# A change to a kernel

A Trainium2 kernel in raw Bass. Each change is traced through the code before it is run; then its result is given, and at the end why.

## The inputs

From the reference program:

~~~python
kernel_name = 'mk_hybrid_d1_jaxref_r8_df8f7e'
~~~

The reference program's inputs, by name, type and shape:

~~~text
L0_attn_a_hidden_state: float32 [4, 512, 128]
L0_attn_a_Wq: float32 [128, 32]
L0_attn_a_bq: float32 [32]
L0_attn_a_Wk: float32 [128, 32]
L0_attn_a_bk: float32 [32]
L0_attn_a_Wv: float32 [128, 32]
L0_attn_a_bv: float32 [32]
L0_attn_a_Wg: float32 [128, 32]
L0_attn_a_bg: float32 [32]
L0_attn_a_Wo: float32 [32, 128]
L0_attn_a_bo: float32 [128]
L0_attn_b_in_proj_w: float32 [128, 512]
L0_attn_b_conv_w: float32 [256, 4]
L0_attn_b_conv_b: float32 [256]
L0_attn_b_x_proj_w: float32 [256, 40]
L0_attn_b_dt_proj_w: float32 [8, 256]
L0_attn_b_dt_proj_b: float32 [256]
L0_attn_b_A_log: float32 [256, 16]
L0_attn_b_D_skip: float32 [256]
L0_attn_b_out_proj_w: float32 [256, 128]
L0_ffn_Wqkv: float32 [6, 128, 3072]
L0_ffn_q_scale: float32 [6, 64]
L0_ffn_k_scale: float32 [6, 64]
L0_ffn_Wo: float32 [6, 1024, 128]
L0_ffn_ln_g: float32 [6, 128]
L0_ffn_ln_b: float32 [6, 128]
L0_ffn_W1: float32 [6, 128, 682]
L0_ffn_b1: float32 [6, 682]
L0_ffn_W2: float32 [6, 341, 128]
L0_ffn_b2: float32 [6, 128]
~~~

## The kernel

This version passes the check below. Parts that the changes do not touch are left out, as marked.

~~~python
import numpy as np
import concourse.bass as bass
from concourse import mybir
from contextlib import ExitStack
F32 = mybir.dt.float32
F32R = mybir.dt.float32r
BF16 = mybir.dt.bfloat16
I32 = mybir.dt.int32
ALU = mybir.AluOpType
ACT = mybir.ActivationFunctionType
AX = mybir.AxisListType
P = 128
B, T, D = 4, 512, 128
EPS = 1e-5
DEPTH, HEADS, DH, WIN = 6, 16, 64, 32
# ... lines 16 to 20 left out
TILES = T // P
# ... lines 22 to 27 left out
PHASE = DEPTH * B
# ... lines 29 to 38 left out
SHIFT = 2 * (CONV - 1)
# ... lines 40 to 46 left out
def wait(eng, sem, value):
    if isinstance(value, int) and value <= 0:
        return
    eng.wait_ge(sem, value)
def build(nc, a):
    ctx = ExitStack()
    with ctx:
        def sb(name, shape, dt=F32):
            return ctx.enter_context(nc.sbuf_tensor(name, shape, dt))
        def sem(name):
            return ctx.enter_context(nc.semaphore(name))
        xm = sb("x_main", [P, B, T])
        xpad = sb("x_ffn", [P, B, SHIFT + T])
        xf = xpad[:, :, SHIFT - 1:]
        ident = sb("ident", [P, P])
        center = sb("center", [P, P])
        mean = sb("mean", [P, P])
        onehot = sb("onehot", [P, 2, P], BF16)
        maskrow = sb("maskrow", [P, CH], BF16)
        eps_t = sb("eps_t", [P, 1])
        rsq_3kk = sb("rsq_3kk", [P, 2 * HEADS])
        CONSTS = ((ident, "ident"), (center, "center"), (mean, "mean"), (onehot, "onehot"), (maskrow, "maskrow"))
        ln_xc = sb("ln_xc", [P, T])
        hidden = sb("hidden", [P, 3, T])
        gelu = sb("gelu", [P, 2, T])
        ln_sq = hidden[:, 1, :]
# ... lines 73 to 78 stand in the diff
        s_ps = [psum[:, 4, :], psum[:, 5, :]]
        o_ps = [psum[:, 6, :], psum[:, 7, :]]
        consts = sem("consts")
        rot_in = sem("rot_in")
        zeroed = sem("zeroed")
        x_in = sem("x_in")
        x_tr = sem("x_tr")
        x_ready = sem("x_ready")
        lnc_mm, lnx_ev, lnv_mm, lnstd_done, ln_rs, ln_diag_done, ln_spread = (
            sem(n) for n in ("lnc_mm", "lnx_ev", "lnv_mm", "lnstd_done", "ln_rs", "ln_diag_done", "ln_spread"))
        out_tr, out_ev, out_st = sem("out_tr"), sem("out_ev"), sem("out_st")
        added = sem("added")
        wqkv_hi = sb("wqkv_hi", [P, 2, 3 * INNER], F32R)
        wqkv_lo = sb("wqkv_lo", [P, 2, 3 * INNER], F32R)
        wqkv_staged = sb("wqkv_staged", [P, 1, WQ])
        live = {}
        live["wo"] = sb("wo", [P, HP, D])
# ... lines 96 to 112 left out
            m["sq"] = fsb("squares", [P, 2, CH])
# ... lines 114 to 148 left out
            gb["sq"] = fsb("gla_state_q", [P, RING, T])
# ... lines 150 to 187 left out
        gs = {n: sem("g_" + n) for n in (
            "in", "zero", "proj_mm", "proj_ev", "spread_sel", "gather_sel", "vb_mm", "kv", "st", "sq", "sum_mm", "o_ev",
            "out_mm")}
        ms = {n: sem("m_" + n) for n in (
# ... lines 192 to 194 left out
        S = {n: sem(n) for n in (
            "xs_hi", "xs_lo", "wstaged", "whi_done", "wconv", "qkv_mm", "sq_done", "m_done", "red_done",
            "seed", "newton", "add_done", "rot_done", "v_ev", "vp0", "vp1", "vp2", "vp3", "pn_done", "oT_ev", "qkT_mm",
            "qkT_ev", "s_mm", "max_done", "sub_done", "den_sum", "exp1_done", "exp0_done", "den_done", "pT_mm", "pT_ev",
# ... lines 199 to 205 stand in the diff
            if c == 0:
                nc.tensor.wait_ge(S["xs_lo"], cnt(it, 1, u, 1))
# ... lines 208 to 216 left out
            nc.tensor.matmul(proj_ps[c % 2], xh, wh, start=True, stop=False)
            nc.tensor.matmul(proj_ps[c % 2], xh, wl, start=False, stop=False)
            nc.tensor.matmul(proj_ps[c % 2], xl, wh, start=False, stop=True).then_inc(S["qkv_mm"], 1)
# ... lines 220 to 302 left out
        def pe_center(e, out=o_ps[0]):
            nc.tensor.wait_ge(S["d1_ev"], cnt(e, 1, TILES))
            nc.tensor.matmul(out, center[:, :], xf[:, e % B, 0:T], start=True, stop=True).then_inc(S["d2_mm"], 1)
        def pe_var(e, out=o_ps[1]):
            nc.tensor.wait_ge(S["xc_ev"], 2 * (e + 1))
            nc.tensor.matmul(out, mean[:, :], ln_sq[:, :], start=True, stop=True).then_inc(S["d3_mm"], 1)
# ... lines 309 to 345 left out
        def pe_norm_center(b, out):
            nc.tensor.wait_ge(x_ready, 2 * B + b + 1)
            wait(nc.tensor, ln_done[2], b)
# ... lines 349 to 355 stand in the diff
                two, three = layer + (j + (u + 2) // TILES) // B, layer + (j + (u + 3) // TILES) // B
                added_ = cnt(it, 1, u)
                proj, nxt, prev = ahead or u + 2 < TILES, ahead or u + 1 < TILES, mlp or u > 0
# ... lines 359 to 365 stand in the diff
                    pe_wo(it, u - 1)
                if nxt:
# ... lines 368 to 371 left out
                    pe_center(it - 1)
                if mlp and u in (1, 2):
# ... lines 374 to 382 stand in the diff
                    pe_norm_center(0, proj_ps[0])
                if proj:
# ... lines 385 to 391 left out
                if norm and u == 2:
                    pe_norm_var(0, proj_ps[1])
# ... lines 394 to 396 left out
                if ahead or u + 3 < TILES:
# ... lines 398 to 428 left out
        def act_square(it, u, c):
            nc.scalar.wait_ge(S["qkv_mm"], cnt(it, NCH, u, c + 1))
            wait(nc.scalar, S["red_done"], cnt(it, QKC, u, c - 1))
            nc.scalar.activation(m["sq"][:, c % 2, :], proj_ps[c % 2], ACT.Square).then_inc(S["sq_done"], 1)
        def act_v(it, u, c):
# ... lines 434 to 437 left out
            nc.scalar.activation(
                m["v"][:, u % 2, :, 256 * c:256 * c + 256].rearrange("p a (i e) -> p i a e", e=DH),
                proj_ps[c % 2].rearrange("p (i a e) -> p i a e", a=2, e=DH), ACT.Copy).then_inc(S["v_ev"], 1)
# ... lines 441 to 456 left out
        def act_probs_t(it, u):
            for g in range(2):
                nc.scalar.wait_ge(S["pT_mm"], cnt(it, 2, u, g + 1))
                wait(nc.scalar, S["o_mm"], cnt(it, 2, u - 1, 2))
                nc.scalar.activation(m["pt"][:, 4 * g:4 * g + 4, :], tr_ps[g].rearrange("p (i q) -> p i q", i=4),
                                     ACT.Copy).then_inc(S["pT_ev"], 1)
        def act_exp_odd(it, u):
# ... lines 464 to 466 left out
            for hp in range(HP):
                last = nc.scalar.activation(m["p"][:, hp, 1, :], s_ps[1][:, 2 * WIN * hp:2 * WIN * (hp + 1)], ACT.Exp,
                                            bias=m["mx"][:, 1, hp:hp + 1],
                                            accum_out=m["den"][:, 1, hp:hp + 1])
            last.then_inc(S["exp1_done"], 1)
        def act_exp_even(it, u):
            nc.scalar.wait_ge(S["sub_done"], cnt(it, 1, u, 1))
            nc.scalar.activation(m["p"][:, :, 0, :], m["p"][:, :, 0, :], ACT.Exp)\
                .then_inc(S["exp0_done"], 1)
        def act_center(e, src=o_ps[0]):
            nc.scalar.wait_ge(S["d2_mm"], e + 1)
            wait(nc.scalar, S["xn1"], e)
            nc.scalar.activation(ln_xc[:, :], src, ACT.Copy).then_inc(S["xc_ev"], 1)
            wait(nc.scalar, S["d5_mm"], e)
# ... lines 481 to 494 stand in the diff
            nc.scalar.activation(ln_rstd[:, :], src, ACT.Ln, bias=eps_t[:, :]).then_inc(S["logv_done"], 1)
            nc.scalar.wait_ge(S["logv_done"], e + 1)
            nc.scalar.activation(ln_rstd[:, :], ln_rstd[:, :], ACT.Exp, scale=-0.5).then_inc(S["rstd_done"], 1)
        def act_gelu(e, j, src=o_ps[1]):
# ... lines 499 to 506 left out
            nc.scalar.activation(m["gl"][:n, j % 2, :], src[:n, :], ACT.Gelu,
                                 bias=m["vec"][:n, 5 + j:6 + j]).then_inc(S["gelu_done"], 1)
        def act_xs(it, u):
# ... lines 510 to 512 left out
            nc.scalar.activation(m["xh"][:, u % 2, :], xf[:, b, t * P:(t + 1) * P], ACT.Copy).then_inc(S["xs_hi"], 1)
        def act_weights(it):
            k = it + B
            nc.scalar.wait_ge(S["wstaged"], (k + 1) * 16)
            nc.scalar.activation(m["wh"][:, (k // 4) % 2, bass.ds((k % 4) * WQ, WQ)], m["wst"][:, 0, :], ACT.Copy)\
                .then_inc(S["whi_done"], 1)
        def act_body(layer, j, mlp, ahead, more, norm=False):
            it = layer * B + j
            for u in range(TILES):
# ... lines 522 to 529 stand in the diff
                    act_square(it, u + 2, 2)
                if nxt:
                    act_qk_t(it, u + 1, (2, 3))
                if proj:
                    act_square(it, u + 2, 3)
                if mlp and u == 0:
                    act_center(it - 1)
# ... lines 537 to 542 stand in the diff
                    act_rstd(it - 1)
                if u == 0 and more:
                    act_weights(it)
                if mlp and u == 2:
                    act_gelu(it - 1, 2)
                if mlp and u in (1, 2):
                    nc.scalar.preload_act_table_set("natural_log_exp_and_others")
                if proj:
                    act_v(it, u + 2, 1)
                if ahead or u + 3 < TILES:
                    act_square(it, u + 3, 0)
                if norm and u == 2:
                    act_norm_square(0, proj_ps[0])
# ... lines 556 to 563 stand in the diff
        def act_ffn(first):
            last = first + PHASE - 1
            act_xs(first, 0)
# ... lines 567 to 575 left out
            nc.scalar.preload_act_table_set("natural_log_exp_and_others")
# ... lines 577 to 594 left out
        V = nc.vector
# ... lines 596 to 619 left out
        def dve_rnorm(it, u):
            n = [0]
            def link(ins):
                n[0] += 1
                ins.then_inc(S["seed"], 1)
                if n[0] < SEED:
                    V.wait_ge(S["seed"], cnt(it, SEED, u, n[0]))
            ss, hs, y, t_ = m["ss"][:, :], m["hs"][:, :], m["ny"][:, :], m["nt"][:, :]
            V.wait_ge(S["red_done"], cnt(it, QKC, u, QKC))
            wait(V, S["newton"], cnt(it, STEPS, u))
# ... lines 630 to 646 left out
        def dve_den(it, u):
            V.wait_ge(S["exp0_done"], cnt(it, 1, u, 1))
            wait(V, S["den_done"], cnt(it, 1, u))
            V.tensor_reduce(m["den"][:, 0, :], m["p"][:, :, 0, :], AX.X, ALU.add).then_inc(S["den_sum"], 1)
# ... lines 651 to 656 left out
        def dve_wo(it, u, src=o_ps[0]):
# ... lines 658 to 661 left out
            V.tensor_tensor(high, src[64:128, 0:P], high, ALU.add).then_inc(S["d1_ev"], 1)
        def dve_norm(e):
# ... lines 664 to 669 left out
            V.tensor_scalar(m["xn"][:, :], m["xn"][:, :], m["vec"][:, 1:2], None, ALU.add).then_inc(S["xn2"], 1)
        def dve_hidden(e, j, src=o_ps[0]):
# ... lines 672 to 674 left out
            V.scalar_tensor_tensor(m["h"][:n, j, :], src[:n, :], m["vec"][:n, 2 + j:3 + j], m["gl"][:n, j % 2, :],
                                   ALU.add, ALU.mult).then_inc(S["hidden_done" if j == 2 else "h_done"], 1)
        def dve_down(e, src=o_ps[0]):
            V.wait_ge(S["d5_mm"], e + 1)
            V.wait_ge(S["d1_ev"], cnt(e, 1, TILES))
            for rows, x in stream(e % B):
                last_ = V.scalar_tensor_tensor(x, src[rows, :], m["vec"][rows, 8:9], x, ALU.add, ALU.add)
            last_.then_inc(S["stream"], 1)
        def dve_sum(b):
            V.wait_ge(S["stream"], PHASE + b + 1)
# ... lines 685 to 694 stand in the diff
                proj, nxt, prev = ahead or u + 2 < TILES, ahead or u + 1 < TILES, mlp or u > 0
# ... lines 696 to 703 stand in the diff
                    dve_wo(it, u - 1)
                if proj:
                    dve_rotate(layer, j, u + 2, (2, 3))
# ... lines 707 to 713 left out
                    dve_rnorm(it, u + 2)
                if mlp and u == 2:
# ... lines 716 to 725 stand in the diff
                    dve_tables(layer + 1, 0)
                if u == 2 and ahead and j == B - 1:
                    dve_tables(layer + 1, 1)
        def dve_weights(it):
# ... lines 730 to 733 left out
            V.tensor_scalar(hi, m["wst"][:, 0, :], 1.0, None, ALU.mult).then_inc(S["whi_done"], 1)
# ... lines 735 to 737 left out
        def dve_ffn(first):
            last, layer = first + PHASE - 1, first // B
# ... lines 740 to 760 left out
        G = nc.gpsimd
        def pool_newton(it, u):
            n = [0]
            def link(ins):
                n[0] += 1
                ins.then_inc(S["newton"], 1)
                G.wait_ge(S["newton"], cnt(it, STEPS, u, n[0]))
            y, t_ = m["ny"][:, :], m["nt"][:, :]
            G.wait_ge(S["seed"], cnt(it, SEED, u, SEED))
            wait(G, S["rot_done"], cnt(it, QKC, u - 1))
# ... lines 771 to 774 left out
        def pool_probs(it, u):
            G.wait_ge(S["den_done"], cnt(it, 1, u, 1))
            for par in range(2):
                p = m["p"][:, :, par, :]
                G.tensor_tensor(p, p, m["rden"][:, u % 2, par, :].unsqueeze(2).to_broadcast([P, HP, 2 * WIN]), ALU.mult).then_inc(S["pn_done"], 1)
        def pool_xs(it, u):
            t, b = u % TILES, (it + u // TILES) % B
            G.wait_ge(S["xs_hi"], cnt(it, 1, u, 1))
            G.tensor_tensor(m["xl"][:, u % 2, :], xf[:, b, t * P:(t + 1) * P], m["xh"][:, u % 2, :].bitcast(F32),
                            ALU.subtract).then_inc(S["xs_lo"], 1)
        def pool_weights(it):
            k = it + B
            at = bass.ds((k % 4) * WQ, WQ)
            G.wait_ge(S["whi_done"], k + 1)
            G.tensor_tensor(m["wl"][:, (k // 4) % 2, at], m["wst"][:, 0, :], m["wh"][:, (k // 4) % 2, at].bitcast(F32),
                            ALU.subtract).then_inc(S["wconv"], 1)
        def pool_rotate(it, u, norm, xs):
            qk = m["qk"][:, u % 2, :]
            wait(G, S["qkT_mm"], cnt(it, 4, u - 1))
            for c in range(QKC):
                G.wait_ge(S["m_done"], cnt(it, QKC, u, c + 1))
# ... lines 796 to 798 left out
                G.tensor_tensor(qk[:, c * CH:(c + 1) * CH].rearrange(half, a=2, e=DH // 2), cos, sin[:, :, ::-1, :], ALU.add)\
                    .then_inc(S["add_done"], 1)
                if norm and c == 0:
# ... lines 802 to 805 left out
            for c in range(QKC):
                G.wait_ge(S["add_done"], cnt(it, QKC, u, c + 1))
# ... lines 808 to 820 stand in the diff
            layer = first // B
            G.wait_ge(zeroed, 3)
# ... lines 823 to 827 left out
            for j in range(B):
                pool_body(layer, j, True, True)
            for l in range(layer + 1, layer + DEPTH - 1):
# ... lines 831 to 837 stand in the diff
            SP.wait_ge(S["v_ev"], cnt(it, 2, u, 2))
            wait(SP, S["o_mm"], (it * TILES + (u - 2)) * 2)
# ... lines 840 to 849 left out
        def sp_weights(k):
            wait(SP, S["wconv"], k)
            SP.dma_start(m["wst"][:, 0, :], a["Wqkv"][(k // 4) % DEPTH, :, bass.ds((k % 4) * WQ, WQ)])\
# ... lines 853 to 861 left out
        def sp_w1(layer):
            wait(SP, S["d4_mm"], 3 * B * layer)
            SP.dma_start(m["w1"][:, :], a["W1"][layer % DEPTH, :, :]).then_inc(S["w1_in"], 16)
# ... lines 865 to 919 left out
        def act_ln(stage):
            n = LN_ORDER[stage] * B
            for b in range(B):
# ... lines 923 to 927 left out
                else:
                    nc.scalar.activation(xf[:, b, 1:1 + T], psum[:, b, :], ACT.Copy).then_inc(lnx_ev, 1)
# ... lines 930 to 936 left out
        def dve_ln(stage):
            n = LN_ORDER[stage] * B
            def scale(b):
                V.wait_ge(ln_spread, n + b + 1)
                if stage % 2:
                    for rows, x in stream(b):
                        last = V.tensor_tensor(x, x, psum[rows, B + b, :], ALU.mult)
                    last.then_inc(ln_done[stage], 1)
                else:
                    V.tensor_tensor(xf[:, b, 1:1 + T], xf[:, b, 1:1 + T], psum[:, B + b, :], ALU.mult)\
                        .then_inc(ln_done[stage], 1)
            for b in range(B):
# ... lines 949 to 953 left out
                V.scalar_tensor_tensor(gelu[:, b % 2, :].rearrange("p (t q) -> p t q", t=TILES),
                                       ident[:, :].unsqueeze(1).to_broadcast([P, TILES, P]), float(P),
                                       ln_cols[:, 1, b, :].unsqueeze(2).to_broadcast([P, TILES, P]),
                                       ALU.mult, ALU.mult).then_inc(ln_diag_done, 1)
            scale(B - 2)
            scale(B - 1)
        def dve_add(stage):
            V.wait_ge(S["stream"], B + PHASE * stage)
# ... lines 962 to 969 left out
        def pe_gla():
            nc.tensor.wait_ge(gs["in"], 16 * len(GLA_IN))
            nc.tensor.wait_ge(ln_done[0], B)
# ... lines 973 to 981 left out
            def gather(v, r):
                nc.tensor.wait_ge(gs["sq"], v + 1)
# ... lines 984 to 1002 left out
            nc.tensor.matmul(s_ps[0], gb["zero"][:, :], gb["v"][:, :], start=False, stop=True).then_inc(gs["sum_mm"], 1)
# ... lines 1004 to 1009 left out
        def act_gla():
            nc.scalar.wait_ge(gs["in"], 16 * len(GLA_IN))
            banks = [proj_ps[0], proj_ps[1], tr_ps[0], tr_ps[1]]
            for j, (dst, func) in enumerate((("q", ACT.Identity), ("k", ACT.Sigmoid), ("g", ACT.Sigmoid),
                                             ("v", ACT.Identity))):
                nc.scalar.wait_ge(gs["proj_mm"], j + 1)
                nc.scalar.activation(gb[dst][:, :], banks[j], func, bias=gb["b"][:, j:j + 1]).then_inc(gs["proj_ev"], 1)
            def select(v, r, first=False):
                if not first:
                    nc.scalar.wait_ge(gs["vb_mm"], v - (RING - 1))
                nc.scalar.activation(gb["spread"][:, r, :, :],
                                     ident[:, :].rearrange("p (b v) -> p b v", v=GK)[:, :, bass.ds(v, 1)]
                                     .to_broadcast([P, B, GK]), ACT.Copy).then_inc(gs["spread_sel"], 1)
# ... lines 1023 to 1033 left out
            nc.scalar.activation(gb["o"][:, :], s_ps[0], ACT.Copy).then_inc(gs["o_ev"], 1)
        def dve_gla():
            V.memset(gb["zero"][:, :], 0.0).then_inc(gs["zero"], 1)
            V.wait_ge(gs["proj_ev"], 4)
            def one(v, r, first=False):
# ... lines 1039 to 1041 left out
                V.tensor_tensor(gla_kv[r], proj_ps[r % 2], gb["k"][:, :], ALU.mult).then_inc(gs["kv"], 1)
                V.wait_ge(gs["kv"], v + 1)
                if not first:
                    V.wait_ge(gs["sq"], v - (RING - 1))
# ... lines 1046 to 1056 left out
        def pool_gla():
            G.wait_ge(gs["proj_ev"], 4)
            def one(v, r, first=False):
                G.wait_ge(gs["st"], v + 1)
                if not first:
                    G.wait_ge(gs["sum_mm"], v - (RING - 1))
                G.tensor_tensor(gb["sq"][:, r, :], gb["st"][:, r, :], gb["q"][:, :], ALU.mult).then_inc(gs["sq"], 1)
# ... lines 1064 to 1071 left out
        front = (psum[:, 6, :], psum[:, 7, :])
# ... lines 1073 to 1076 left out
        def sp_mamba(sp):
            sp.wait_ge(S["qkT_mm"], cnt(PHASE, 4, 0))
            sp.wait_ge(S["rot_done"], cnt(PHASE, QKC, 0))
            sp.dma_start(mb["taps"][:], a["mb_taps"].to_broadcast([P, CONV, DIN])).then_inc(ms["in"], 16)
# ... lines 1081 to 1084 left out
        T_ = nc.tensor
        def mb_conv(b, j, taps):
            if 0 in taps:
                T_.wait_ge(ms["zero"], b + 1)
                T_.wait_ge(ln_done[2], b + 1)
            if 0 in taps and b > 0:
                T_.wait_ge(ms["delta"], 2 * b)
                if j == 1 and b > 1:
                    T_.wait_ge(x_ready, 3 * B + b - 1)
# ... lines 1094 to 1098 left out
        def mb_gate(b, j):
            T_.wait_ge(ms["u_ev"], 2 * b + j + 1)
            T_.matmul(front[j], mb["win"][:, DIN + P * j:DIN + P * j + P], xf[:, b, 1:1 + T], start=True, stop=True)\
                .then_inc(ms["z_mm"], 1)
        def mb_x_proj(b):
            T_.wait_ge(ms["u_ev"], 2 * b + 2)
            T_.wait_ge(ms["z_ev"], 2 * b + 1)
# ... lines 1106 to 1108 left out
        def mb_dt_proj(b, j):
            T_.wait_ge(ms["low"], b + 1)
            if j == 0:
                T_.wait_ge(ms["z_ev"], 2 * b + 2)
            else:
                T_.wait_ge(ms["rest"], b + 1)
            T_.matmul(dt_ps[j], mb["dtw"][:, P * j:P * j + P], mb["xdt"][:, :], start=True, stop=True)\
                .then_inc(ms["dt_mm"], 1)
        def mb_spread(s):
            b, n = divmod(s, NST)
            if n == 0:
                T_.wait_ge(ms["lo"], b + 1)
            if s >= 2:
                T_.wait_ge(ms["h"], 2 * s - 2)
            T_.matmul(mb_b[s % 2], mb["bc"][:, n, :], mb["parts"][:, b % 2, :], start=True, stop=True)\
                .then_inc(ms["b_mm"], 1)
            wait(T_, ms["c_ev"], s)
            T_.matmul(mb_c, mb["bc"][:, NST + n, :], mb["parts"][:, b % 2, :], start=True, stop=True)\
                .then_inc(ms["c_mm"], 1)
        def mb_skip(b):
            wait(T_, ms["yo"], 2 * b)
            for j in range(2):
                last = T_.matmul(mb_y[j], mb["skip"][:, j, :], mb["u"][:, j, :], start=True, stop=False)
            last.then_inc(ms["skip_mm"], 1)
        def mb_state_sum(s, j):
            T_.wait_ge(ms["hc"], 2 * s + j + 1)
            T_.matmul(mb_y[j], ident[:, :], mb["hc"][:, s % 2, j, :], start=False, stop=(s % NST == NST - 1))\
                .then_inc(ms["y_mm"], 1)
        def mb_out(b):
            T_.wait_ge(ms["yo"], 2 * b + 2)
            T_.wait_ge(ms["delta"], 2 * min(b + 2, B))
            for j in range(2):
                last = T_.matmul(out_ps, mb["wout"][:, j, :], mb["yo"][:, j, :], start=(j == 0), stop=(j == 1))
# ... lines 1142 to 1159 stand in the diff
            pe_tail_up(e, 1)
            mb_x_proj(0)
            pe_tail_up(e, 2)
# ... lines 1163 to 1168 stand in the diff
                b, n = divmod(s, NST)
                if n == 1:
                    mb_skip(b)
# ... lines 1172 to 1179 left out
                if b + 1 < B:
                    if n == 0 and b == 0:
                        T_.wait_ge(ms["delta"], 2)
# ... lines 1183 to 1197 stand in the diff
                        mb_gate(b + 1, 1)
                    if n == 6:
                        mb_x_proj(b + 1)
                    if n == 7:
                        mb_dt_proj(b + 1, 0)
                        mb_dt_proj(b + 1, 1)
            mb_state_sum(STEPS_M - 1, 0)
            mb_state_sum(STEPS_M - 1, 1)
            mb_out(B - 1)
        A_ = nc.scalar
        def mb_silu(b):
            A_.wait_ge(ms["conv_mm"], 2 * b + 2)
            wait(A_, ms["skip_mm"], b)
            wait(A_, ms["du"], 2 * b)
            for j in range(2):
                A_.activation(mb["u"][:, j, :], front[j], ACT.Silu, bias=mb["cols"][:, j, 0:1]).then_inc(ms["u_ev"], 1)
            wait(A_, ms["yo"], 2 * (b - 1))
            for j in range(2):
                A_.wait_ge(ms["z_mm"], 2 * b + j + 1)
                A_.activation(mb["zs"][:, b % 2, j, :], front[j], ACT.Silu).then_inc(ms["z_ev"], 1)
        def mb_first_part(b):
            A_.wait_ge(ms["xd_mm"], b + 1)
            wait(A_, ms["dt_mm"], 2 * b)
            A_.activation(mb["xdt"][:, :], front[0][0:RANK, :], ACT.Copy).then_inc(ms["low"], 1)
            wait(A_, ms["c_mm"], NST * (b - 1))
            A_.activation(mb["parts"][:, b % 2, :], front[0], ACT.Copy).then_inc(ms["hi"], 1)
        def mb_middle_part(b):
            A_.wait_ge(ms["rest"], b + 1)
            A_.activation(mb["parts"][64:P, b % 2, :], mb["rest"][64:P, :], ACT.Copy).then_inc(ms["mid"], 1)
        def mb_dt_exp(b, j):
            A_.wait_ge(ms["dt_mm"], 2 * b + j + 1)
            A_.activation(mb["rl"][:, j, :], dt_ps[j], ACT.Relu, bias=mb["b2"][:, j:j + 1]).then_inc(ms["relu"], 1)
            A_.activation(mb["ab"][:, j, :], dt_ps[j], ACT.Abs, bias=mb["b2"][:, j:j + 1]).then_inc(ms["abs"], 1)
            A_.wait_ge(ms["abs"], 2 * b + j + 1)
            wait(A_, ms["poly"], 2 * QUADS * b)
            A_.activation(mb["e"][:, j, :], mb["ab"][:, j, :], ACT.Exp, scale=-1.0).then_inc(ms["exp"], 1)
        def mb_quad(b, i, j):
            A_.wait_ge(ms["exp"], 2 * b + j + 1)
            if i > 0:
                A_.wait_ge(ms["poly"], 2 * QUADS * b + 2 * (i - 1) + j + 1)
            A_.activation(dt_ps[j], mb["e"][:, j, :], ACT.Square, bias=mb["quad"][:, i:i + 1]).then_inc(ms["quad"], 1)
        def mb_relu_back(b, j):
            A_.wait_ge(ms["relu"], 2 * b + j + 1)
            A_.wait_ge(ms["poly"], 2 * QUADS * b + 2 * (QUADS - 1) + j + 1)
            A_.activation(dt_ps[j], mb["rl"][:, j, :], ACT.Copy).then_inc(ms["quad"], 1)
        def mb_decay(s):
            b, n = divmod(s, NST)
            for j in range(2):
                if n == 0:
                    A_.wait_ge(ms["delta"], 2 * b + j + 1)
                if s >= 2:
                    A_.wait_ge(ms["h"], 2 * s + j - 3)
                A_.activation(mb["da"][:, s % 2, j, :], mb["dl"][:, b % 2, j, :], ACT.Exp,
                              scale=mb["a"][:, j, n:n + 1]).then_inc(ms["da"], 1)
            A_.wait_ge(ms["c_mm"], s + 1)
            wait(A_, ms["hc"], 2 * (s - 1))
# ... lines 1254 to 1262 stand in the diff
            mb_silu(0)
            act_gelu(e, 0, tail_ps[0][1])
# ... lines 1265 to 1267 left out
            A_.wait_ge(ms["cols"], 2 + QUADS)
            mb_middle_part(0)
            for j in range(2):
                mb_dt_exp(0, j)
# ... lines 1272 to 1277 stand in the diff
                b, n = divmod(s, NST)
                mb_decay(s)
# ... lines 1280 to 1286 stand in the diff
                    if n == 7:
                        mb_first_part(b + 1)
                    if n == 8:
                        mb_middle_part(b + 1)
                    if n == 9:
# ... lines 1292 to 1302 left out
        def dve_mamba():
            e = PHASE - 1
# ... lines 1305 to 1311 stand in the diff
            V.wait_ge(ms["a1"], 1)
            V.tensor_scalar(mb["a"][:, :, :], mb["a"][:, :, :], -1.0, None, ALU.mult).then_inc(ms["cols"], 1)
            def rest_part(b):
                V.wait_ge(ms["hi"], b + 1)
                V.tensor_tensor(mb["rest"][64:P, :], front[0][64:P, :], mb["parts"][64:P, b % 2, :], ALU.subtract)\
# ... lines 1317 to 1321 left out
            def poly(b, i, j):
# ... lines 1323 to 1325 left out
                V.scalar_tensor_tensor(mb["pl"][:, j, :], dt_ps[j], LOG1P_QUADS[i][1], mb["pl" if i else "e"][:, j, :],
                                       ALU.add, ALU.mult).then_inc(ms["poly"], 1)
            def delta(b, j):
# ... lines 1329 to 1331 left out
                V.scalar_tensor_tensor(mb["dl"][:, b % 2, j, :], mb["pl"][:, j, :], LOG1P_LEAD, dt_ps[j],
                                       ALU.mult, ALU.add).then_inc(ms["delta"], 1)
            def inputs(s):
                b, n = divmod(s, NST)
                V.wait_ge(ms["b_mm"], s + 1)
                for j in range(2):
# ... lines 1338 to 1341 left out
                    V.tensor_tensor(bu_ps[s % 2][j], mb_b[s % 2], mb["du"][:, b % 2, j, :], ALU.mult).then_inc(ms["bu"], 1)
            def scan(s):
                for j in range(2):
# ... lines 1345 to 1347 left out
                    V.tensor_tensor_scan(mb["h"][:, s % 2, j, :], mb["da"][:, s % 2, j, :], bu_ps[s % 2][j], 0.0,
                                         ALU.mult, ALU.add).then_inc(ms["h"], 1)
            def gated(b):
                V.wait_ge(ms["z_ev"], 2 * b + 2)
                wait(V, ms["out_mm"], b)
                for j in range(2):
                    V.wait_ge(ms["y_mm"], 2 * NST * b + 2 * (NST - 1) + j + 1)
                    V.tensor_tensor(mb["yo"][:, j, :], mb_y[j], mb["zs"][:, b % 2, j, :], ALU.mult).then_inc(ms["yo"], 1)
            def residual(b):
                V.wait_ge(ms["out_mm"], b + 1)
                V.tensor_tensor(xm[:, b, :], xm[:, b, :], out_ps, ALU.add).then_inc(x_ready, 1)
# ... lines 1359 to 1361 left out
            dve_hidden(e, 2, tail_ps[2][0])
            last_part(0)
# ... lines 1364 to 1369 stand in the diff
                delta(0, j)
            for s in range(STEPS_M):
                b, n = divmod(s, NST)
                inputs(s)
                if b + 1 < B and n == 7:
                    rest_part(b + 1)
                if b + 1 < B and n == 8:
# ... lines 1377 to 1383 stand in the diff
                    residual(b - 1)
                if b + 1 < B and n in (10, 11, 12, 13):
# ... lines 1386 to 1389 left out
                    delta(b + 1, 1)
            gated(B - 1)
# ... lines 1392 to 1397 stand in the diff
            for j in range(2):
                G.tensor_tensor(mb["skip"][:, j, :], ident[:, :], mb["cols"][:, j, 2:3].to_broadcast([P, P]), ALU.mult)\
                    .then_inc(ms["weights"], 1)
            def du(b, j):
                G.wait_ge(ms["delta"], 2 * b + j + 1)
# ... lines 1403 to 1408 stand in the diff
                b, n = divmod(s, NST)
                G.wait_ge(ms["c_ev"], s + 1)
                for j in range(2):
                    G.wait_ge(ms["h"], 2 * s + j + 1)
# ... lines 1413 to 1418 stand in the diff
        block = ctx.enter_context(nc.Block())
        xin = a["x"].rearrange("b (t p) c -> p (b t) c", p=P)
# ... lines 1421 to 1463 left out
        def _(act):
# ... lines 1465 to 1471 left out
            act.wait_ge(ln_done[3], B)
            act_ffn(PHASE)
            for g in range(B):
                act.wait_ge(out_tr, g + 1)
                nc.scalar.activation(xrows[:, 4 * g:4 * g + 4, :], tr_ps[g % 2].rearrange("p (i c) -> p i c", i=4),
                                     ACT.Copy).then_inc(out_ev, 1)
        def dve_ffn_start(n, stage):
            V.memset(m["kt"][:, :, 0:WIN], 0.0).then_inc(zeroed, 1)
            V.wait_ge(rot_in, 16)
            V.wait_ge(ln_done[stage], B)
            V.wait_ge(zeroed, 3 + n)
        @block.vector
        def _(dve):
            V.memset(xpad[:, :, 0:SHIFT], 0.0).then_inc(zeroed, 1)
            V.memset(eps_t[:, :], EPS).then_inc(zeroed, 1)
# ... lines 1487 to 1510 left out
def constants():
# ... lines 1512 to 1517 left out
    scale = np.power(base[None, :], power[:, None]).astype(np.float32)
# ... lines 1519 to 1597 left out
~~~

## The check

Each version is built for the chip and then run in the instruction-level simulator with its race detector on. The run must end, and the outputs must be finite and agree with the reference within bounds. A version can fail by a data race, a semaphore race, a deadlock, NaN or inf, wrong values, a read of memory that it has not written, or a refusal by the build. The simulator fills memory that was never written with NaN and refuses most reads of bytes that still belong to an earlier tile.

## Change 1, to the kernel above

~~~diff
--- before.py
+++ after.py
@@ -73,6 +73,7 @@
         ln_rstd = gelu[:, 1, :]
         ln_cols = sb("ln_cols", [P, 2, B, TILES])
         norm_sq = sb("norm_sq", [P, T])
+        norm_cols = sb("norm_cols", [P, 3, TILES])
         psum = ctx.enter_context(nc.psum_tensor("psum", [P, 8, CH], F32))
         proj_ps = [psum[:, 0, :], psum[:, 1, :]]
         tr_ps = [psum[:, 2, :], psum[:, 3, :]]
@@ -199,7 +200,8 @@
             "o_mm", "wo_in", "w1_in", "w2_in", "vec_in", "qks_in", "rots_done", "d1_mm", "d1_ev",
             "d2_mm", "xc_ev", "d3_mm", "logv_done", "rstd_done", "xn1", "xn2", "d4_mm",
             "gelu_done", "h_done", "hidden_done", "d5_mm", "stream")}
-        N = {n: sem("norm_" + n) for n in ("center_mm", "sq", "var_mm", "log", "rs")}
+        N = {n: sem("norm_" + n) for n in (
+            "center_mm", "sq", "centered", "var_mm", "var", "log", "seed", "newton", "diag", "spread_mm")}
         ln_done = [sem("ln0_done"), S["stream"], sem("ln2_done"), sem("ln3_done")]
         vp_sem = [S["vp0"], S["vp1"], S["vp2"], S["vp3"]]
         def pe_proj(it, u, c, layer):
@@ -349,7 +351,12 @@
             nc.tensor.matmul(out, center[:, :], xm[:, b, :], start=True, stop=True).then_inc(N["center_mm"], 1)
         def pe_norm_var(b, out):
             nc.tensor.wait_ge(N["sq"], b + 1)
-            nc.tensor.matmul(out, mean[:, :], norm_sq[:, :], start=True, stop=True).then_inc(N["var_mm"], 1)
+            for t in range(TILES):
+                last = nc.tensor.matmul(out[:, t:t + 1], norm_sq[:, t * P:(t + 1) * P], mean[:, 0:1], start=True, stop=True)
+            last.then_inc(N["var_mm"], 1)
+        def pe_norm_spread(b, out):
+            nc.tensor.wait_ge(N["diag"], b + 1)
+            nc.tensor.matmul(out, mean[:, :], norm_sq[:, :], start=True, stop=True).then_inc(N["spread_mm"], 1)
         def pe_body(layer, j, mlp, ahead, norm=False):
             it = layer * B + j
             for u in range(TILES):
@@ -359,7 +366,7 @@
                 if nxt:
                     pe_qk_t(it, u + 1, prev, (0, 1))
                 if norm and u == 3:
-                    pe_norm_center(1, proj_ps[0])
+                    pe_norm_spread(0, proj_ps[1])
                 if proj:
                     pe_proj(it, u + 2, 2, two)
                 if prev:
@@ -374,9 +381,9 @@
                     pe_up(it - 1, u - 1, added_)
                 if mlp and u == 3:
                     pe_down(it - 1, added_)
+                if norm and u == 3:
+                    pe_norm_center(1, proj_ps[0])
                 pe_probs_t(it, u, nxt)
-                if norm and u == 3:
-                    pe_norm_var(1, proj_ps[1])
                 if nxt:
                     pe_scores(it, u + 1, 0)
                 if norm and u == 2:
@@ -481,14 +488,16 @@
             nc.scalar.activation(ln_sq[:, :], src, ACT.Square).then_inc(S["xc_ev"], 1)
         def act_norm_square(b, src):
             nc.scalar.wait_ge(N["center_mm"], b + 1)
-            wait(nc.scalar, N["var_mm"], b)
+            wait(nc.scalar, N["spread_mm"], b)
             nc.scalar.activation(norm_sq[:, :], src, ACT.Square).then_inc(N["sq"], 1)
-        def act_norm_rstd(b, src):
+            nc.scalar.activation(xf[:, b, 1:1 + T], src, ACT.Copy).then_inc(N["centered"], 1)
+        def act_norm_seed(b, src):
             nc.scalar.wait_ge(N["var_mm"], b + 1)
-            rs = xf[:, b, 1:1 + T]
-            nc.scalar.activation(rs, src, ACT.Ln, bias=eps_t[:, :]).then_inc(N["log"], 1)
+            wait(nc.scalar, N["diag"], b)
+            nc.scalar.activation(norm_cols[:, 0, :], src[:, 0:TILES], ACT.Identity, bias=eps_t[:, :]).then_inc(N["var"], 1)
+            nc.scalar.activation(norm_cols[:, 1, :], src[:, 0:TILES], ACT.Ln, bias=eps_t[:, :]).then_inc(N["log"], 1)
             nc.scalar.wait_ge(N["log"], b + 1)
-            nc.scalar.activation(rs, rs, ACT.Exp, scale=-0.5).then_inc(N["rs"], 1)
+            nc.scalar.activation(norm_cols[:, 1, :], norm_cols[:, 1, :], ACT.Exp, scale=-0.5).then_inc(N["seed"], 1)
         def act_rstd(e, src=o_ps[1]):
             nc.scalar.wait_ge(S["d3_mm"], e + 1)
             wait(nc.scalar, S["hidden_done"], e)
@@ -522,8 +531,6 @@
                 proj, nxt = ahead or u + 2 < TILES, ahead or u + 1 < TILES
                 if ahead or u + 3 < TILES:
                     act_xs(it, u + 3)
-                if norm and u == 3:
-                    act_norm_square(1, proj_ps[0])
                 if nxt:
                     act_qk_t(it, u + 1, (0, 1))
                 if proj:
@@ -537,6 +544,8 @@
                 if mlp and u in (1, 2):
                     act_gelu(it - 1, u - 1)
                 act_probs_t(it, u)
+                if norm and u == 3:
+                    act_norm_square(1, proj_ps[0])
                 if proj:
                     act_v(it, u + 2, 0)
                 if mlp and u == 0:
@@ -556,8 +565,8 @@
                 if nxt:
                     act_exp_odd(it, u + 1)
                     act_exp_even(it, u + 1)
-                if norm and u >= 2:
-                    act_norm_rstd(u - 2, proj_ps[1])
+                if norm and u == 2:
+                    act_norm_seed(0, proj_ps[1])
                 act_out_t(it, u)
                 if ahead or u + 3 < TILES:
                     act_square(it, u + 3, 1)
@@ -685,10 +694,11 @@
             for rows, x in stream(b):
                 last = V.tensor_tensor(xm[rows, b, :], xm[rows, b, :], x, ALU.add)
             last.then_inc(x_ready, 1)
-        def dve_norm_scale(b, src):
-            V.wait_ge(N["rs"], b + 1)
+        def dve_norm_scale(b, rs):
+            V.wait_ge(N["spread_mm"], b + 1)
+            V.wait_ge(N["centered"], b + 1)
             V.memset(xpad[0:64, b, SHIFT - 1:SHIFT], 0.0).then_inc(ms["zero"], 1)
-            V.tensor_tensor(xf[:, b, 1:1 + T], src, xf[:, b, 1:1 + T], ALU.mult).then_inc(ln_done[2], 1)
+            V.tensor_tensor(xf[:, b, 1:1 + T], xf[:, b, 1:1 + T], rs, ALU.mult).then_inc(ln_done[2], 1)
         def dve_body(layer, j, mlp, ahead, norm=False):
             it = layer * B + j
             for u in range(TILES):
@@ -696,8 +706,10 @@
                 if proj:
                     dve_rotate(layer, j, u + 2, (0,))
                 dve_den(it, u)
-                if norm and u >= 2:
-                    dve_sum(u - 2)
+                if norm and u == 2:
+                    dve_sum(0)
+                if norm and u == 3:
+                    dve_norm_scale(0, proj_ps[1])
                 if proj:
                     dve_rotate(layer, j, u + 2, (1,))
                 if prev:
@@ -716,10 +728,8 @@
                     dve_hidden(it - 1, 2)
                 if nxt:
                     dve_softmax_in(it, u + 1)
-                if norm and u == 3:
-                    dve_sum(2)
                 if norm and u >= 2:
-                    dve_norm_scale(u - 2, proj_ps[0])
+                    dve_sum(u - 1)
                 if mlp and u == 0:
                     dve_norm(it - 1)
                 if u == 0 and ahead and j == B - 1:
@@ -808,13 +818,30 @@
                 part = qk[:, c * CH:(c + 1) * CH].rearrange("p (h e) -> p h e", e=DH)
                 G.tensor_tensor(part, part, m["rn"][:, u % 2, HC * c:HC * c + HC].unsqueeze(2)
                                 .to_broadcast([P, HC, DH]), ALU.mult).then_inc(S["rot_done"], 1)
-        def pool_body(layer, j, ahead, more):
+        def pool_norm(b):
+            var, y, t_ = norm_cols[:, 0, :], norm_cols[:, 1, :], norm_cols[:, 2, :]
+            G.wait_ge(N["var"], b + 1)
+            G.wait_ge(N["seed"], b + 1)
+            G.tensor_tensor(t_, y, y, ALU.mult).then_inc(N["newton"], 1)
+            G.wait_ge(N["newton"], 4 * b + 1)
+            G.tensor_tensor(t_, t_, var, ALU.mult).then_inc(N["newton"], 1)
+            G.wait_ge(N["newton"], 4 * b + 2)
+            G.tensor_scalar(t_, t_, -0.5 * P, 1.5 * P, ALU.mult, ALU.add).then_inc(N["newton"], 1)
+            G.wait_ge(N["newton"], 4 * b + 3)
+            G.tensor_tensor(y, y, t_, ALU.mult).then_inc(N["newton"], 1)
+            G.wait_ge(N["newton"], 4 * b + 4)
+            G.tensor_tensor(norm_sq[:, :].rearrange("p (t q) -> p t q", t=TILES),
+                            ident[:, :].unsqueeze(1).to_broadcast([P, TILES, P]),
+                            y.unsqueeze(2).to_broadcast([P, TILES, P]), ALU.mult).then_inc(N["diag"], 1)
+        def pool_body(layer, j, ahead, more, norm=False):
             it = layer * B + j
             for u in range(TILES):
                 if ahead or u + 2 < TILES:
                     pool_rotate(it, u + 2, True, ahead or u + 3 < TILES)
                 else:
                     pool_probs(it, u)
+                if norm and u == 2:
+                    pool_norm(0)
                 if u == 0 and more:
                     pool_weights(it)
         def pool_ffn(first):
@@ -831,7 +858,7 @@
                 for j in range(B):
                     pool_body(l, j, True, True)
             for j in range(B):
-                pool_body(layer + DEPTH - 1, j, j < B - 1, j < B - 1 or first == 0)
+                pool_body(layer + DEPTH - 1, j, j < B - 1, j < B - 1 or first == 0, first == 0 and j == B - 1)
         SP = nc.sync
         def sp_pairs(it, u):
             t = u % TILES
@@ -1142,18 +1169,19 @@
             last.then_inc(ms["out_mm"], 1)
         def pe_mamba():
             e = PHASE - 1
+            pe_norm_var(1, proj_ps[1])
             pe_wo(e, 3, s_ps[0])
-            pe_norm_center(2, proj_ps[0])
+            pe_norm_spread(1, proj_ps[1])
             mamba_in(T_)
             T_.wait_ge(ms["weights"], 3)
             T_.wait_ge(S["oT_ev"], cnt(PHASE, 2, 0))
-            T_.wait_ge(ln_done[2], 1)
             mb_conv(0, 0, (0, 1))
-            pe_norm_var(2, proj_ps[1])
             pe_center(e, s_ps[0])
+            pe_norm_center(2, proj_ps[0])
             mb_conv(0, 0, (2, 3))
             pe_var(e, s_ps[1])
             mb_conv(0, 1, range(CONV))
+            pe_norm_var(2, proj_ps[1])
             pe_tail_up(e, 0)
             mb_gate(0, 0)
             mb_gate(0, 1)
@@ -1163,6 +1191,7 @@
             mb_dt_proj(0, 0)
             mb_dt_proj(0, 1)
             pe_tail_down(e)
+            pe_norm_spread(2, proj_ps[1])
             T_.wait_ge(ln_done[2], 3)
             mb_spread(0)
             for s in range(STEPS_M):
@@ -1183,15 +1212,17 @@
                         pe_norm_center(3, front[0])
                     if n == 1 and b == 0:
                         pe_norm_var(3, front[1])
-                    if n == (2 if b == 0 else 0):
+                    if n == 2 and b == 0:
+                        pe_norm_spread(3, front[1])
+                    if n == (3 if b == 0 else 0):
                         if b == 0:
                             T_.wait_ge(ln_done[2], B)
                         mb_conv(b + 1, 0, (0, 1))
-                    if n == (3 if b == 0 else 2):
+                    if n == (4 if b == 0 else 2):
                         mb_conv(b + 1, 0, (2, 3))
-                    if n == (4 if b == 0 else 3):
+                    if n == (5 if b == 0 else 3):
                         mb_conv(b + 1, 1, (0, 1))
-                    if n == (5 if b == 0 else 4):
+                    if n == (6 if b == 0 else 4):
                         mb_conv(b + 1, 1, (2, 3))
                     if n == 5:
                         mb_gate(b + 1, 0)
@@ -1254,9 +1285,9 @@
             A_.activation(mb["c"][:, s % 2, :], mb_c, ACT.Copy).then_inc(ms["c_ev"], 1)
         def act_mamba():
             e = PHASE - 1
+            act_norm_seed(1, proj_ps[1])
+            act_center(e, s_ps[0])
             act_norm_square(2, proj_ps[0])
-            act_center(e, s_ps[0])
-            act_norm_rstd(2, proj_ps[1])
             act_rstd(e, s_ps[1])
             mamba_in(A_)
             A_.activation(mb["a"][:, :, :], mb["alog"][:, :, :], ACT.Exp).then_inc(ms["a1"], 1)
@@ -1272,6 +1303,8 @@
             for i in range(QUADS):
                 for j in range(2):
                     mb_quad(0, i, j)
+                if i == 0:
+                    act_norm_seed(2, proj_ps[1])
             for j in range(2):
                 mb_relu_back(0, j)
             for s in range(STEPS_M):
@@ -1280,7 +1313,7 @@
                 if s == 1:
                     act_norm_square(3, front[0])
                 if s == 2:
-                    act_norm_rstd(3, front[1])
+                    act_norm_seed(3, front[1])
                 if b + 1 < B:
                     if n == 6:
                         mb_silu(b + 1)
@@ -1305,7 +1338,7 @@
             for i, (mid, _) in enumerate(LOG1P_QUADS):
                 V.memset(mb["quad"][:, i:i + 1], mid).then_inc(ms["cols"], 1)
             dve_wo(e, 3, s_ps[0])
-            dve_norm_scale(2, proj_ps[0])
+            dve_norm_scale(1, proj_ps[1])
             dve_norm(e)
             mamba_in(V)
             V.tensor_scalar(mb["b2"][:, :], mb["cols"][:, :, 1], 2.0, None, ALU.mult).then_inc(ms["cols"], 1)
@@ -1364,6 +1397,8 @@
             dve_down(e, tail_ps[1][0])
             dve_sum(3)
             for i in range(QUADS):
+                if i == 2:
+                    dve_norm_scale(2, proj_ps[1])
                 for j in range(2):
                     poly(0, i, j)
             for j in range(2):
@@ -1377,7 +1412,7 @@
                     last_part(b + 1)
                 scan(s)
                 if s == 2:
-                    dve_norm_scale(3, front[0])
+                    dve_norm_scale(3, front[1])
                 if b > 0 and n == 0:
                     gated(b - 1)
                 if b > 0 and n == 2:
@@ -1392,6 +1427,7 @@
             residual(B - 1)
         def pool_mamba():
             mamba_in(G)
+            e = PHASE - 1
             G.tensor_tensor(mb["wt"][:, :, :], mb["taps"][:, :, :],
                             mb["win"][:, 0:DIN].unsqueeze(1).to_broadcast([P, CONV, DIN]), ALU.mult)\
                 .then_inc(ms["weights"], 1)
@@ -1403,6 +1439,8 @@
                 wait(G, ms["bu"], 2 * NST * (b - 1))
                 G.tensor_tensor(mb["du"][:, b % 2, j, :], mb["dl"][:, b % 2, j, :], mb["u"][:, j, :], ALU.mult)\
                     .then_inc(ms["du"], 1)
+            pool_norm(1)
+            pool_norm(2)
             du(0, 0)
             du(0, 1)
             for s in range(STEPS_M):
@@ -1413,6 +1451,8 @@
                     wait(G, ms["y_mm"], 2 * s + j - 3)
                     G.tensor_tensor(mb["hc"][:, s % 2, j, :], mb["h"][:, s % 2, j, :], mb["c"][:, s % 2, :], ALU.mult)\
                         .then_inc(ms["hc"], 1)
+                if s == 1:
+                    pool_norm(3)
                 if b + 1 < B and n == NST - 2:
                     du(b + 1, 0)
                     du(b + 1, 1)
~~~

### Trace

1. Hunks in order.
- SBUF: `norm_cols` [P,3,TILES], 48 bytes a partition.
- Semaphores: `N` grows from 5 to 10 names.
- `pe_norm_var` makes four one-column matmuls. `pe_norm_spread` reads `norm_sq` and writes a bank.
- `pe_body`: spread(0) in bank 1 at u=3; center(1) moves down; var(1) moves to `pe_mamba`.
- ACT: `act_norm_square` also writes `xf[:, b, 1:1+T]`; `act_norm_seed` replaces rstd; calls move.
- DVE: `dve_norm_scale` takes the spread bank; sums and scales move.
- Pool: `pool_norm`, called at u=2, twice in `pool_mamba`, and at s=1.
- `pe_mamba`: var, spread and center are reordered; in the step loop the conv calls for b=0 go from n=2,3,4,5 to n=3,4,5,6.
- `act_mamba`, `dve_mamba`: seed(2) after quad 0, scale(2) at poly i=2, scale(3) from `front[1]`.

2. Arithmetic. `out[:, t:t+1]` gets `norm_sq[:, tP:(t+1)P].T @ mean[:,0:1]`, shape [128,1]: the variance of each token if `mean` holds 1/P. Newton forms y(1.5 - 0.5·var·y²)·P, and the diagonal matmul with `mean` divides P out again, giving y on every partition. Four `start=True` matmuls share a bank: does a later one destroy an earlier column? The Trainium skill's PSUM page says `first_mm` clears bits, not data, and nothing accumulates here. The columns survive. Pool touches only SBUF operands.

3. `norm_sq` reuse. Is diag(b) ordered after var(b) has read the squares? `G.wait_ge(N["var"], b + 1)` follows ACT's wait on `var_mm`, so yes. Square(b) has `wait(nc.scalar, N["spread_mm"], b)`, so it follows the last read of the previous diagonal. `norm_cols` is guarded by `wait(nc.scalar, N["diag"], b)`. Pool's chain waits on 4b+1 to 4b+4, four increments a call: the last call, b=3, ends at 16. All agree.

4. `xf` for batch b. Is the copy ordered after `dve_sum(b)` read the stream? Copy waits `center_mm` b+1, PE's center waits `x_ready` 2B+b+1, and that comes from `dve_sum`. Scale waits `centered` b+1 and `spread_mm` b+1. Closed.

5. Last FFN body, b=0. DVE u=2: sum(0), later sum(1). PE u=2: center(0), var(0). ACT: square(0), seed(0). Pool: probs(2), then norm(0), giving diag=1. PE u=3: spread(0). DVE u=3: `dve_den`, then scale(0), giving `ln_done[2]`=1. PE center(1) waits `x_ready` 2B+2 and `ln_done[2]` 1; both come from work already issued. ACT square(1) comes after `act_probs_t(it, 3)`, whose PE source comes after center(1) and needs Pool's probs(3). No cycle.

6. Tail, b=1 and 2. PE var(1) needs sq=2; ACT seed(1) heads `act_mamba`; Pool norm(1) follows its weights; PE spread(1) comes before `mamba_in(T_)`, while Pool passes `mamba_in(G)` before norm(1). The DMAs' gates are partly left out, but the printed ones are `qkT_mm` and `rot_done`. Center(2) waits `ln_done[2]`=2, from scale(1). Seed(2) stands after quads i=0, which wait only on `exp`; spread(2) follows `pe_tail_down`; scale(2) is at poly i=2; then PE's wait for `ln_done[2]` 3 is met. No cycle.

7. Bank 1 is now held from var(2) to scale(2) across `pe_tail_up` 0 to 2. Do `tail_ps` banks include bank 1? The definition of `tail_ps` is left out, so this stays undecided and carries no weight.

8. Steps with b=0, norm(3). PE s=0: center(3) in bank 6 after `delta` 2. ACT s=1: square(3). PE s=1: var(3) in bank 7. ACT s=2: seed(3) after decay(2). Pool, end of s=1: norm(3), needing that seed; decay(2) needs `hc` 2, from Pool s=0, and `c_mm` 3. The lines that issue `mb_spread(2)` are left out, but the earlier version waited at PE n=2 for scale(3), which stands behind `inputs(2)` and its `b_mm` 3, so that spread is issued before this point. Pool gives diag=4, PE s=2 spreads, DVE s=2 scales after `scan(2)`, and `ln_done[2]`=4. PE passes its wait at n=3.

9. The moved convs, with b=0 (b+1=1):
- n=3: `mb_conv(1, 0, (0, 1))`
- n=4: `mb_conv(1, 0, (2, 3))`
- n=5: `mb_conv(1, 1, (0, 1))`, then, unmoved, `if n == 5:` `mb_gate(b + 1, 0)` and `mb_gate(b + 1, 1)`
- n=6: `mb_conv(1, 1, (2, 3))`, then `mb_x_proj(1)`

Can gate(1,0) go before the last half of conv j=1? `mb_gate` has `T_.wait_ge(ms["u_ev"], 2 * b + j + 1)`, here 3. `mb_silu(0)` gave 2. The third comes from `mb_silu(1)`, which begins with `A_.wait_ge(ms["conv_mm"], 2 * b + 2)`, here 4.

10. Count `conv_mm`. The increment stands in left-out lines. Thresholds of 2b+2 mean two a batch, one for each completed j; one increment per call would give three for batch 0 (two halves and one whole) and four for each later batch, out of step with the thresholds. So batch 0 gives 2, conv(1,0) ends at 3 at n=4, and the fourth comes with taps (2,3) of j=1 at n=6. At n=5 the count is 3.

11. Can anything else free it? PE issues its stream in order, and n=6 lies behind the gate's wait at n=5. ACT calls `mb_silu(1)` at n=6 and stops there for `conv_mm` 4. PE waits for `u_ev` 3 from ACT; ACT waits for `conv_mm` 4 from PE. Before the change taps (2,3) of j=1 were at n=5, printed above the gate, so the chain closed. For b=1 and 2 the half stays at n=4, ahead of the gate; only b=0 fails.

12. Weighing. The norm chain, its buffers and its waits hold as far as printed. The tail bank question cannot be decided. The cycle between `mb_gate(1, 0)` and `mb_conv(1, 1, (2, 3))` exists on every schedule, since it follows from program order. The forecast is a hang in step s=5 of the Mamba part: PE on `u_ev`, ACT soon after on `conv_mm`, and the other engines behind them.

Verdict before the run: it deadlocks (chance of passing: 3 in 100).

### Result

The version deadlocked.

~~~text
DeadlockException: Deadlock detected!
simulate(): machine quiescent with 33 timeline(s) still parked — deadlock:
  Core 0: ACT waits for PE, PE waits for ACT.
  The program has branches, so an instruction said to be still to come may never run.
  Core 0: ACT is stuck at I-52643 (EventSemaphore, just before kernel.py:1244): m_conv_mm (Sem135) is 3 and must be >= 4. PE I-25054 (Matmult, kernel.py:1122) would add 1, but comes 7 instructions after I-25042, where PE is stuck; 4 more instructions would add to it.
  Core 0: PE is stuck at I-25042 (Matmult, kernel.py:1128): m_u_ev (Sem136)
~~~

## Trying a fix

Steps 9 to 11 found this fault: ACT's `m_conv_mm` at 3, needing 4, is `mb_silu(1)`; PE's `m_u_ev` wait is `mb_gate(1, 0)`. The message is cut before PE's count. Moving only the last convolution half back to n=5 restores the order.

~~~diff
--- before.py
+++ after.py
@@ -1223,5 +1223,5 @@
                     if n == (5 if b == 0 else 3):
                         mb_conv(b + 1, 1, (0, 1))
-                    if n == (6 if b == 0 else 4):
+                    if n == (5 if b == 0 else 4):
                         mb_conv(b + 1, 1, (2, 3))
                     if n == 5:
~~~

At s=5 PE now issues both halves for j=1 before the gate, so `conv_mm` can reach 4 and ACT can supply `u_ev` 3. Spread(3) and the later start of the other convolution parts stay. No count or space changes. The remaining risk is a fault after s=5 that the hang hid, or wrong values from the norm chain; the tail banks were passed without a reported race, which weighs for a pass. Chance of passing: 86 in 100.

The patched version passed the check.

The run confirms that with both j=1 halves issued at n=5, ahead of the gates, the program ends and its values agree; the patched version was not run on a chip. The patch cures the fault and adds no wait. It gives up the change's one-step delay of the last half, so nothing separates the two halves now. Moving both `mb_gate` calls behind that half at n=6 is another place to mend, not tested here.

## Why change 1 failed

A wait may stand in an in-order queue only if every instruction of that same queue that it needs, directly or through other engines, stands ahead of it. The order of the two `if` blocks, both at n=5 for batch 0, was the only protection before the change; no wait in `mb_gate` can bring a later matmul forward. The Trainium skill's TensorE page lets PE reorder only LDWEIGHTS and calls ScalarE's queue strict FIFO, so a chip would hang too (not run).

The trace in hindsight. The forecast was right, and by the real cause. Steps 9 to 11 decided it and hold. Step 10 inferred two `conv_mm` increments per batch from thresholds, because the increment lines are left out; the run's count agrees with it. Step 8 rested partly on the left-out call of `mb_spread(2)`; the failing run reached the gate of n=5, so the norm(3) handshake did not block. Step 7's doubt about `tail_ps` and bank 1 lies in lines that the patched version keeps, and that version passed the simulator; this says nothing certain about a chip.

To carry over. When producer calls are moved later in a queue, list every call that now stands ahead of them and check that none waits, even through another engine, on one of the moved producers.
